# A change to a kernel

A Trainium2 kernel in Tile for eight cores. Each change is traced through the code before it is run; then its result is given, and at the end why.

## The inputs

From the reference program:

~~~python
kernel_name = 'mk_recurrent_d1_jaxref_r4_818ee7'
_drawn_inputs = setup_float32
def setup_float32(seed: int=0):
    np.random.seed(seed)
    _w = jnp.asarray
    def _L0_attn_setup():
        import jax, jax.numpy as jnp
        import numpy as np
        THETA_BASE = 10000.0
        def _rope_tables(head_dim, seq_len):
            inv_freq = 1.0 / THETA_BASE ** (jnp.arange(0, head_dim, 2, dtype=jnp.float32) / head_dim)
            pos = jnp.arange(seq_len, dtype=jnp.float32)
            angles = pos[:, None] * inv_freq[None, :]
            angles = jnp.concatenate([angles, angles], axis=1)
            return (jnp.cos(angles), jnp.sin(angles))
        def _apply_rope(x, cos, sin):
            hd = x.shape[-1]
            x1, x2 = (x[..., :hd // 2], x[..., hd // 2:])
            rotated = jnp.concatenate([-x2, x1], axis=-1)
            return x * cos + rotated * sin
        key = jax.random.key(0)
        ks = jax.random.split(key, 5)
        b, s, d = (2, 512, 256)
        x = jax.random.normal(ks[0], (b, s, d), dtype=jnp.float32)
        scale = 1.0 / np.sqrt(d)
        W_q = jax.random.normal(ks[1], (d, d), dtype=jnp.float32) * scale
        W_k = jax.random.normal(ks[2], (d, d), dtype=jnp.float32) * scale
        W_v = jax.random.normal(ks[3], (d, d), dtype=jnp.float32) * scale
        W_o = jax.random.normal(ks[4], (d, d), dtype=jnp.float32) * scale
        return {'x': x, 'W_q': W_q, 'W_k': W_k, 'W_v': W_v, 'W_o': W_o}
    _L0_attn_in = _L0_attn_setup()
    def _L0_ffn_setup():
        import jax, jax.numpy as jnp
        import numpy as np
        DIM = 256
        MLP_MULT = 4
        NUM_EXPERTS = 8
        EXPERT_HIDDEN = MLP_MULT * DIM // NUM_EXPERTS
        key = jax.random.key(0)
        k_x, k_r, k_fc, k_pj = jax.random.split(key, 4)
        x = jax.random.normal(k_x, (4, 1024, DIM), dtype=jnp.float32)
        w_router = jax.random.normal(k_r, (NUM_EXPERTS, DIM), dtype=jnp.float32) * (1.0 / np.sqrt(DIM))
        w_fc = jax.random.normal(k_fc, (NUM_EXPERTS, EXPERT_HIDDEN, DIM), dtype=jnp.float32) * (1.0 / np.sqrt(DIM))
        w_proj = jax.random.normal(k_pj, (NUM_EXPERTS, DIM, EXPERT_HIDDEN), dtype=jnp.float32) * (1.0 / np.sqrt(EXPERT_HIDDEN))
        return {'x': x, 'w_router': w_router, 'w_fc': w_fc, 'w_proj': w_proj}
    _L0_ffn_in = _L0_ffn_setup()
    _d = {'L0_attn_x': _L0_attn_in['x'], 'L0_attn_W_q': _L0_attn_in['W_q'], 'L0_attn_W_k': _L0_attn_in['W_k'], 'L0_attn_W_v': _L0_attn_in['W_v'], 'L0_attn_W_o': _L0_attn_in['W_o'], 'L0_ffn_w_router': _L0_ffn_in['w_router'], 'L0_ffn_w_fc': _L0_ffn_in['w_fc'], 'L0_ffn_w_proj': _L0_ffn_in['w_proj']}
    _x0 = _d['L0_attn_x']
    _d['L0_attn_x'] = jax.random.normal(jax.random.fold_in(jax.random.key(0), 1), (16, 1024, 256), dtype=_x0.dtype)
    del _x0
    return _d
def setup_float32(seed=0):
    import zlib
    import numpy as np
    out = dict(_drawn_inputs(seed))
    spreads = {}
    factors = {}
    for name, (base, spread) in spreads.items():
        noise = np.random.default_rng([zlib.crc32(name.encode()), seed]).standard_normal(out[name].shape)
        drawn = base * np.exp(spread * noise) if base else spread * noise
        out[name] = jnp.asarray(drawn.astype(out[name].dtype))
    for name, factor in factors.items():
        out[name] = (out[name] * factor).astype(out[name].dtype)
    return out
def setup_inputs():
    return {k: jnp.asarray(v).astype(jnp.bfloat16) for k, v in setup_float32(0).items()}
~~~

## The kernel

This version passes the check below. Lines that stand in the diff are not repeated here, as marked.

~~~python
import numpy as np
import ml_dtypes
from concourse import mybir, bass
from concourse.libnrt import get_dma_mask_from_physical, PhysicalAddress, logical_to_physical_core_id
ET = mybir.EngineType
ALU = mybir.AluOpType
AF = mybir.ActivationFunctionType
AX = mybir.AxisListType
bf = mybir.dt.bfloat16
f32 = mybir.dt.float32
i32 = mybir.dt.int32
P = 128
BIG = 1.0e30
SAFE_NORM = 240.0
def input_shard_spec():
    return {"L0_attn_x": (("core_a", "core_b", "hbm"), None, None)}
def _tables():
    pos = np.arange(1024, dtype=np.float32)
    inv = (1.0 / 10000.0 ** (np.arange(0, 16, 2, dtype=np.float32) / 16)).astype(np.float32)
    row = np.arange(P) % 16
    ang = (pos[None, :] * inv[row % 8][:, None]).astype(np.float32)
    cos = np.cos(ang)
    sin = np.sin(ang) * np.where(row < 8, -1.0, 1.0)[:, None]
    return np.stack([cos, sin], axis=1).astype(ml_dtypes.bfloat16)
# ... lines 25 to 42 stand in the diff
    c_f = nc.inline_tensor(np.concatenate([eom, thr], axis=1).astype(np.float32), name="cf")
    with (
        tc.sbuf_pool(name="cst", bufs=1) as cp,
        tc.sbuf_pool(name="wk", bufs=2) as wk,
        tc.sbuf_pool(name="esp", bufs=10) as esp,
        tc.psum_pool(name="ps_sc", bufs=3) as ps_sc,
        tc.psum_pool(name="ps_ad", bufs=1) as ps_ad,
        tc.psum_pool(name="ps_fl", bufs=1) as ps_fl,
# ... lines 51 to 106 stand in the diff
                if state["h"] == 0:
                    state["t"] = ps_sc.tile([P, 2, 512], f32, name="sc")
                a = state["t"][:, state["h"]]
                state["h"] ^= 1
                return a
            t = ps_fl.tile([P, 512], f32, name="fl")
# ... lines 113 to 217 stand in the diff
            m3 = wk.tile([32, 32], f32, name="m3")
            V.transpose(out=m3[:], in_=m2[:])
            m4 = wk.tile([1, 1], f32, name="m4")
# ... lines 221 to 230 stand in the diff
            V.tensor_scalar(out=mr[:], in0=mr[:], scalar1=1.0 / 256.0, scalar2=None, op0=ALU.mult)
            w32 = wk.tile([8, 256], f32, name="w32")
            V.tensor_scalar(out=w32[:], in0=wrn[:], scalar1=mr[:], scalar2=None, op0=ALU.subtract)
            hl = wk.tile([32, 256], bf, name="hl")
            V.tensor_copy(out=hl[0:8], in_=w32[:])
            lo = wk.tile([8, 256], bf, name="lo")
            V.tensor_tensor(out=lo[:], in0=w32[:], in1=hl[0:8], op=ALU.subtract)
            for n, s in enumerate((hl[0:8], lo[:])):
                for k in range(2):
                    pt = bps()
                    T.transpose(pt[:, 0:8], s[:, k * 128:k * 128 + 128], ident[0:8, 0:8])
                    V.tensor_copy(out=wrc[:, k, n * 8:n * 8 + 8], in_=pt[:, 0:8])
        def router():
            p = fps()
            for t in range(16):
                for k in range(2):
                    T.matmul(p[:, t * 16:t * 16 + 16], xT[:, k, t * 128:t * 128 + 128], wrc[:, k], start=(t == 0 and k == 0), stop=(k == 1), skip_group_check=True)
            lg = wk.tile([P, 16, 8], f32, name="lg")
            l2 = wk.tile([P, 16, 16], f32, name="l2")
            V.tensor_copy(out=l2[:], in_=p[:, 0:256].rearrange("p (t e) -> p t e", e=16))
            V.tensor_tensor(out=lg[:], in0=l2[:, :, 0:8], in1=l2[:, :, 8:16], op=ALU.add)
            mx = wk.tile([P, 16], f32, name="mx")
            V.reduce_max(out=mx[:], in_=lg[:], axis=AX.X)
            seen = wk.tile([P, 16], f32, name="seen")
            V.memset(seen[:], 1.0)
            for e in range(8):
                ge = wk.tile([P, 16], f32, name="ge")
                V.tensor_tensor(out=ge[:], in0=lg[:, :, e], in1=mx[:], op=ALU.is_ge)
                V.tensor_tensor(out=ge[:], in0=ge[:], in1=seen[:], op=ALU.mult)
                V.tensor_copy(out=oh[:, :, e], in_=ge[:])
                V.tensor_tensor(out=seen[:], in0=seen[:], in1=ge[:], op=ALU.subtract)
            pt = bps()
            for t in range(8):
                T.transpose(pt[0:8, t * 128:t * 128 + 128], oh[:, t], ident)
            V.tensor_copy(out=ohT[:, 0:1024], in_=pt[0:8, :])
            pt = bps()
            for t in range(8):
# ... lines 268 to 286 stand in the diff
            ck = slice(c * 512, c * 512 + 512)
            if e == 0:
                OBc[c] = cp.tile([P, 8, 512], bf, name="OB")
                for ee in range(8):
# ... lines 291 to 297 stand in the diff
            V.tensor_scalar(out=l[:], in0=hm[:], scalar1=0.0, scalar2=-0.75, op0=ALU.min, op1=ALU.mult)
            V.tensor_tensor(out=l[:], in0=l[:], in1=hm[:], op=ALU.add)
            if e == 0:
                gt[c] = cp.tile([P, 8, 512], bf, name="gt")
            V.tensor_tensor(out=gt[c][:, e], in0=l[:], in1=hm[:], op=ALU.mult)
        def ffn_o(c, hf):
            p = fps()
            for tt in range(2):
                t = 2 * hf + tt
# ... lines 307 to 315 stand in the diff
        def scores(b, i, m, e, pr):
            diag = pr == i
            n = 384 if diag else 512
            q0 = b * 1024 + i * 256
            res = []
            tiles = [ps_sc.tile([P, 2, 512], f32, name="sc") for _ in range(2)]
            for kb in range(2):
                for j in range(4):
                    rows = slice(32 * j, 32 * j + 32)
                    k0 = b * 1024 + (2 * pr + kb) * 128
                    o = tiles[j // 2][:, j % 2]
                    if kb == 1 and diag:
                        T.matmul(o[:, 256:384], kE[rows, e, m, k0:k0 + 128], qT[rows, m, q0 + 128:q0 + 256], start=False, stop=True, skip_group_check=True)
                    else:
                        T.matmul(o[:, kb * 256:kb * 256 + 256], kE[rows, e, m, k0:k0 + 128], qT[rows, m, q0:q0 + 256], start=(kb == 0), stop=True, skip_group_check=True)
            for u in range(2):
                es = esp.tile([P, 2, 512], bf, name="es")
                S.activation(out=es[:, :, 0:n], in_=tiles[u][:, :, 0:n], func=AF.Exp, scale=0.25)
                if diag:
                    a = es[:, :, 0:512].rearrange("p u (s q) -> p u s q", s=2)[:, :, :, 0:128]
                    G.affine_select(out=a, in_=a, pattern=[[0, 2], [0, 2], [1, 128]], compare_op=ALU.is_ge, fill=0.0, base=0, channel_multiplier=-1)
                res.append(es)
            return res
# ... lines 339 to 359 stand in the diff
            for tt in range(2):
# ... lines 361 to 373 stand in the diff
                if r == 0:
                    if slot == 0:
                        cc.wait_entry_barrier(synchronizes=[recv[:, :, :, :, :]])
                    tot = sum(bin(get_dma_mask_from_physical(logical_to_physical_core_id((arm.logical + k) % 128, arm.node_id_4), me)).count("1") for k in range(1, 8))
                    cc.wait_inc(cc.sems[slot], tot, acquire=[recv[g]])
                    nc.sync.dma_start(out=of2[1:8, g], in_=recv[g].rearrange("r t p d -> r (t p d)"))
# ... lines 380 to 386 stand in the diff
            iot = big1[:, 0]
            G.iota(iot, pattern=[[1, 1024]], base=0, channel_multiplier=0, allow_small_or_imprecise_dtypes=True)
            for b in range(2):
                with tc.For_i(0, 8, 1) as qi:
                    qs = wk.tile([P, 2, P], bf, name="qs")
                    V.tensor_copy(out=qs[:], in_=qT[:, :, bass.ds(qi * 128 + b * 1024, 128)])
                    th = wk.tile([P, 1], f32, name="thr")
# ... lines 394 to 400 stand in the diff
                            ac = ps_ad.tile([P, 512], f32, name="ad")
                            for e in range(2):
                                sc = ps_sc.tile([P, 2, 512], f32, name="sc")
                                for hf in range(2):
                                    T.matmul(sc[:, hf], qs[rows, m], kE[rows, e, m, b * 1024 + hf * 512:b * 1024 + hf * 512 + 512], start=True, stop=True)
                                big2 = cp.tile([P, 2, 1024], f32, name="OB")
                                sm, ex = big2[:, 0], big2[:, 1]
                                V.tensor_tensor(out=sm, in0=sc[:].rearrange("p a c -> p (a c)"), in1=msk, op=ALU.add)
                                mx = wk.tile([P, 1], f32, name="smx")
                                V.reduce_max(out=mx[:], in_=sm, axis=AX.X)
                                V.tensor_scalar(out=mx[:], in0=mx[:], scalar1=-0.25, scalar2=None, op0=ALU.mult)
                                den = wk.tile([P, 1], f32, name="den")
                                V.memset(den[:], 0.0)
                                S.activation(out=ex, in_=sm, func=AF.Exp, bias=mx[:], scale=0.25, accum_out=den[:])
# ... lines 415 to 455 stand in the diff
                fill.append(lambda c=c, e=e: ffn_h(c, e))
            for hf in range(2):
                fill.append(lambda c=c, hf=hf: ffn_o(c, hf))
        pos = [0]
        lim = [n_b0]
        def pop(k):
            for _ in range(k):
# ... lines 463 to 494 stand in the diff
        fv = nc.values_load(flag[0:1, 0:1], min_val=0, max_val=1)
        with tc.If(fv > 0):
            slow()
        with tc.collective(replica_groups=[list(range(8))], shared_outs=[recv[:, :, :, :, :]], sems=8) as cc:
            slot = [0]
# ... lines 500 to 513 stand in the diff
~~~

## The check

Each version is built for the chip and then run in the instruction-level simulator with its race detector on. The run must end, and the outputs must be finite and agree with the reference within bounds. A version can fail by a data race, a semaphore race, a deadlock, NaN or inf, wrong values, a read of memory that it has not written, or a refusal by the build. The simulator fills memory that was never written with NaN and refuses most reads of bytes that still belong to an earlier tile. Tile gives a tile its slot at its first write; tiles of one tag take their slots in the order in which the code first writes them, while other ready work may be reordered; a deadlock over slots is found when the kernel is built.

## Change 1, to the kernel above

~~~diff
--- before.py
+++ after.py
@@ -25,18 +25,16 @@
 def kernel(tc, ins, outs):
     nc = tc.nc
     V, G, S, T = nc.vector, nc.gpsimd, nc.scalar, nc.tensor
-    x = ins["L0_attn_x"][:, :, :].flatten_outer_dims().rearrange("(t p) d -> p t d", p=P)
+    xf = ins["L0_attn_x"][:, :, :].flatten_outer_dims()
+    x = xf.rearrange("(t p) d -> p t d", p=P)
     of = outs[0][:, :, :].flatten_outer_dims().rearrange("(r g t p) d -> r g p t d", r=8, g=8, p=P)
     of2 = outs[0][:, :, :].flatten_outer_dims().rearrange("(r g t) d -> r g (t d)", r=8, g=8)
     c_tab = nc.inline_tensor(_tables(), name="ctab")
-    ident_np = np.eye(P, dtype=np.float32).astype(ml_dtypes.bfloat16)
-    c_id = nc.inline_tensor(ident_np, name="cid")
+    ident_np = np.eye(P, dtype=np.float32)
     col = np.arange(P)
     nb = (col[:, None] // 16 == (np.arange(32)[None, :] // 4)).astype(np.float32)
-    eo = np.zeros((P, 2, 32), np.float32)
-    eo[:, 0, :16] = 1.0
-    eo[:, 1, 16:] = 1.0
-    consts = np.concatenate([ident_np.astype(np.float32), nb, eo.reshape(P, 64)], axis=1).astype(ml_dtypes.bfloat16)
+    sel = (col[:, None] == 32 * np.arange(4)[None, :] + 16).astype(np.float32)
+    consts = np.concatenate([ident_np, nb, sel], axis=1).astype(ml_dtypes.bfloat16)
     c_all = nc.inline_tensor(consts, name="call")
     eom = np.stack([(col % 32 < 16), (col % 32 >= 16)], axis=1).astype(np.float32)
     thr = (np.arange(P)[:, None] + 128.0 * (np.arange(16)[None, :] % 8)).astype(np.float32)
@@ -51,56 +49,47 @@
         tc.tile_pool(name="dr", bufs=1, space=bass.MemoryType.DRAM) as dr,
     ):
         xs = cp.tile([P, 16, 256], bf, name="xs")
+        xn = cp.tile([P, 16, 256], bf, name="xn")
+        xnT = cp.tile([P, 2, 2048], bf, name="xnT")
         xT = cp.tile([P, 2, 2048], bf, name="xT")
         tab = cp.tile([P, 2, 1024], bf, name="tab")
-        cons = cp.tile([P, 224], bf, name="cons")
+        cons = cp.tile([P, 164], bf, name="cons")
         cf = cp.tile([P, 18], f32, name="cf")
-        ident, nbl = cons[:, 0:128], cons[:, 128:160]
-        eow = cons[:, 160:224].rearrange("p (a c) -> p a c", a=2)
+        ident, nbl, sel4 = cons[:, 0:128], cons[:, 128:160], cons[:, 160:164]
         wq = cp.tile([P, 3, 2, 256], bf, name="wq")
-        wo = cp.tile([P, 2, 256], bf, name="wo")
-        wc = cp.tile([P, 3, 2, 256], bf, name="wc")
+        wo4 = cp.tile([P, 2, 2, 256], bf, name="wo4")
         wrot = cp.tile([P, 2, 2, 256], bf, name="wrot")
-        wfn = cp.tile([P, 8, 256], bf, name="wfn")
-        wpn = cp.tile([P, 2, 8, 128], bf, name="wpn")
         w1 = cp.tile([P, 2, 8, 128], bf, name="w1")
         w2 = cp.tile([P, 8, 256], bf, name="w2")
         wrn = cp.tile([8, 256], bf, name="wrn")
         wrc = cp.tile([P, 2, 16], bf, name="wrc")
-        onesd = cp.tile([P, P], bf, name="onesd")
-        ones1 = cp.tile([P, P], bf, name="ones1")
         qT = cp.tile([P, 2, 2048], bf, name="qT")
         kE = cp.tile([P, 2, 2, 2048], bf, name="kE")
         Vt = cp.tile([P, 16, 16, 32], bf, name="Vt")
-        ctx = cp.tile([P, 2, 2048], bf, name="ctx")
-        ctxS = cp.tile([P, 2, 1024], bf, name="ctxS")
-        r_f = cp.tile([P, 16], f32, name="r_f")
-        r2h = cp.tile([P, 16], f32, name="r2h")
+        ctx = cp.tile([P, 2, 2, 2048], bf, name="ctx")
+        ctxS = cp.tile([P, 2, 2, 1024], bf, name="ctxS")
         oh = cp.tile([P, 16, 8], bf, name="oh")
         ohT = cp.tile([8, 2048], bf, name="ohT")
         U = cp.tile([P, 16, 256], bf, name="U")
-        mxs = cp.tile([32, 4], f32, name="mxs")
+        st6 = cp.tile([P, 16, 6], f32, name="st6")
+        mv = cp.tile([P, 16, 2], f32, name="mv")
+        r_f = cp.tile([P, 16], f32, name="r_f")
+        mxs = cp.tile([32, 8], f32, name="mxs")
         flag = cp.tile([1, 1], i32, name="flag")
-        fin = cp.tile([P, 8, 2, 256], bf, name="fin")
         recv = nc.dram_tensor("recv", [8, 7, 2, P, 256], bf)
         ohD = dr.tile([8, 2048], bf, name="ohD")
-        for c in range(4):
-            nc.sync.dma_start(out=xs[:, 4 * c:4 * c + 4], in_=x[:, 4 * c:4 * c + 4])
-            if c == 0:
-                nc.scalar.dma_start(out=cons[:], in_=c_all[:, :])
-                for n, w in enumerate(("L0_attn_W_q", "L0_attn_W_k", "L0_attn_W_v")):
-                    nc.scalar.dma_start(out=wq[:, n], in_=ins[w][:, :].rearrange("(k p) d -> p k d", p=P))
-                nc.scalar.dma_start(out=tab[:], in_=c_tab[:, :, :])
-                nc.sync.dma_start(out=cf[:], in_=c_f[:, :])
-        nc.sync.dma_start(out=wo[:], in_=ins["L0_attn_W_o"][:, :].rearrange("(k p) d -> p k d", p=P))
-        nc.sync.dma_start(out=wrn[:], in_=ins["L0_ffn_w_router"][:, :])
-        nc.sync.dma_start(out=wfn[:], in_=ins["L0_ffn_w_fc"][:, :, :].rearrange("e p d -> p e d"))
-        for k in range(2):
-            nc.sync.dma_start(out=wpn[:, k], in_=ins["L0_ffn_w_proj"][:, k * 128:(k + 1) * 128, :].rearrange("e p h -> p e h"))
-        V.memset(onesd[:], 1.0 / 256.0)
-        V.memset(ones1[:], 1.0)
-        G.memset(Vt[:], 0.0)
-        G.memset(ctxS[:], 0.0)
+        nc.sync.dma_start(out=xs[:, 0:2], in_=x[:, 0:2])
+        nc.scalar.dma_start(out=cons[:], in_=c_all[:, :])
+        for n, w in enumerate(("L0_attn_W_q", "L0_attn_W_k")):
+            nc.scalar.dma_start(out=wq[:, n], in_=ins[w][:, :].rearrange("(k p) d -> p k d", p=P))
+        nc.sync.dma_start(out=xs[:, 2:4], in_=x[:, 2:4])
+        nc.sync.dma_start(out=tab[:, :, 0:512], in_=c_tab[:, :, 0:512])
+        nc.sync.dma_start(out=wq[:, 2], in_=ins["L0_attn_W_v"][:, :].rearrange("(k p) d -> p k d", p=P))
+        nc.sync.dma_start(out=cf[:], in_=c_f[:, :])
+        nc.sync.dma_start(out=xs[:, 4:8], in_=x[:, 4:8])
+        nc.sync.dma_start(out=tab[:, :, 512:1024], in_=c_tab[:, :, 512:1024])
+        nc.sync.dma_start(out=xs[:, 8:16], in_=x[:, 8:16])
+        G.memset(Vt[:, 0:4], 1.0)
         state = {"pre": True, "t": None, "h": 0}
         def fps(dt=f32, shape=(P, 512)):
             if state["pre"]:
@@ -113,105 +102,102 @@
             return t[:]
         def bps():
             return fps().bitcast(bf)
-        for n in range(3):
-            mp = fps()
+        def rotw(n):
+            src = wq[:, n].rearrange("p k (h t e) -> p k h t e", t=2, e=8)
+            dst = wrot[:, n].rearrange("p k (h t e) -> p k h t e", t=2, e=8)
             for k in range(2):
-                T.matmul(mp[:, 0:256], onesd[:], wq[:, n, k], start=(k == 0), stop=(k == 1))
-            for k in range(2):
-                V.tensor_tensor(out=wc[:, n, k], in0=wq[:, n, k], in1=mp[:, 0:256], op=ALU.subtract)
-            if n < 2:
-                src = wc[:, n].rearrange("p k (h t e) -> p k h t e", t=2, e=8)
-                dst = wrot[:, n].rearrange("p k (h t e) -> p k h t e", t=2, e=8)
-                for k in range(2):
-                    for t in range(2):
-                        G.tensor_copy(out=dst[:, k, :, t], in_=src[:, k, :, 1 - t])
-        st6 = cp.tile([P, 16, 6], f32, name="st6")
-        mv = cp.tile([P, 16, 2], f32, name="mv")
-        def load_T(c):
-            for hf in range(2):
-                pt = bps()
-                for tt in range(2):
-                    t = 4 * c + 2 * hf + tt
-                    for k in range(2):
-                        T.transpose(pt[:, k * 256 + tt * 128:k * 256 + tt * 128 + 128], xs[:, t, k * 128:k * 128 + 128], ident)
-                o = xT[:, :, (4 * c + 2 * hf) * 128:(4 * c + 2 * hf + 2) * 128]
-                src = pt[:, 0:512].rearrange("p (k t) -> p k t", k=2)
-                if hf == 0:
-                    S.copy(out=o, in_=src)
-                else:
-                    V.tensor_copy(out=o, in_=src)
-        def stats(c):
-            sl = slice(4 * c, 4 * c + 4)
-            for t in range(4 * c, 4 * c + 4):
+                for t in range(2):
+                    G.tensor_copy(out=dst[:, k, :, t], in_=src[:, k, :, 1 - t])
+        def ln(a, b):
+            sl = slice(a, b)
+            n = b - a
+            for t in range(a, b):
                 V.bn_stats(out=st6[:, t], in_=xs[:, t])
+            for t in range(a, b):
                 V.bn_aggr(out=mv[:, t], in_=st6[:, t])
-            v = wk.tile([P, 4], f32, name="v")
-            y = wk.tile([P, 4], f32, name="y")
-            a = wk.tile([P, 4], f32, name="a")
+            v = wk.tile([P, n], f32, name="v%d" % n)
+            y = wk.tile([P, n], f32, name="y%d" % n)
+            q = wk.tile([P, n], f32, name="a%d" % n)
+            sh = wk.tile([P, n], i32, name="sh%d" % n)
             V.tensor_scalar(out=v[:], in0=mv[:, sl, 1], scalar1=1e-5, scalar2=None, op0=ALU.add)
-            sh = wk.tile([P, 4], i32, name="sh")
             V.tensor_scalar(out=sh[:], in0=v[:].bitcast(i32), scalar1=1, scalar2=None, op0=ALU.arith_shift_right)
             V.tensor_scalar(out=y[:].bitcast(i32), in0=sh[:], scalar1=-1.0, scalar2=1597463007.0, op0=ALU.mult, op1=ALU.add)
             for it in range(3):
-                V.tensor_tensor(out=a[:], in0=y[:], in1=y[:], op=ALU.mult)
-                V.scalar_tensor_tensor(out=a[:], in0=a[:], scalar=-0.5, in1=v[:], op0=ALU.mult, op1=ALU.mult)
+                V.tensor_tensor(out=q[:], in0=y[:], in1=y[:], op=ALU.mult)
+                V.scalar_tensor_tensor(out=q[:], in0=q[:], scalar=-0.5, in1=v[:], op0=ALU.mult, op1=ALU.mult)
                 dst = r_f[:, sl] if it == 2 else y[:]
-                V.scalar_tensor_tensor(out=dst, in0=a[:], scalar=1.5, in1=y[:], op0=ALU.add, op1=ALU.mult)
-            V.scalar_tensor_tensor(out=r2h[:, sl], in0=r_f[:, sl], scalar=0.5, in1=r_f[:, sl], op0=ALU.mult, op1=ALU.mult)
-        rt = {}
-        def rtab(c):
-            dg = wk.tile([P, 4, P], bf, name="dg")
-            for j in range(4):
-                V.tensor_scalar(out=dg[:, j], in0=ident, scalar1=r_f[:, 4 * c + j:4 * c + j + 1], scalar2=None, op0=ALU.mult)
-            rp = fps()
-            T.matmul(rp, ones1[:], dg[:].rearrange("p a b -> p (a b)"), start=True, stop=True)
-            t = wk.tile([P, 2, 512], bf, name="rt")
-            p0 = (c % 2) * 512
-            for j in range(2):
-                V.tensor_tensor(out=t[:, j], in0=rp, in1=tab[:, j, p0:p0 + 512], op=ALU.mult)
-            rt[c] = t
-        def qk(c, n, m):
-            ck = slice(c * 512, c * 512 + 512)
+                V.scalar_tensor_tensor(out=dst, in0=q[:], scalar=1.5, in1=y[:], op0=ALU.add, op1=ALU.mult)
+            for t in range(a, b):
+                V.tensor_scalar(out=xn[:, t], in0=xs[:, t], scalar1=mv[:, t, 0:1], scalar2=r_f[:, t:t + 1], op0=ALU.subtract, op1=ALU.mult)
+        def trans_pe(a, eng):
+            pt = bps()
+            for tt in range(2):
+                for k in range(2):
+                    T.transpose(pt[:, k * 256 + tt * 128:k * 256 + tt * 128 + 128], xn[:, a + tt, k * 128:k * 128 + 128], ident)
+            o = xnT[:, :, a * 128:a * 128 + 256]
+            src = pt[:, 0:512].rearrange("p (k t) -> p k t", k=2)
+            if eng is S:
+                S.copy(out=o, in_=src)
+            else:
+                V.tensor_copy(out=o, in_=src)
+        def trans_dma(a, b):
+            for t in range(a, b):
+                nc.sync.dma_start_transpose(out=xnT[:, :, t * 128:t * 128 + 128], in_=xn[:, t])
+        def qk(t0, w, n, m, hold):
+            ck = slice(t0, t0 + w)
+            p0 = t0 % 1024
             tt = wk.tile([P, 2, 512], bf, name="tt")
-            for j, w in enumerate((wc[:, n], wrot[:, n])):
+            def half(j, p):
+                wt = (wq if j == 0 else wrot)[:, n]
+                for k in range(2):
+                    T.matmul(p, wt[:, k, m * 128:m * 128 + 128], xnT[:, k, ck], start=(k == 0 and (w == 512 or j == 0)), stop=(k == 1), skip_group_check=True)
+            def fin():
+                a, b = tt[:, 0, 0:w], tt[:, 1, 0:w]
+                if n == 0:
+                    V.tensor_tensor(out=qT[:, m, ck], in0=a, in1=b, op=ALU.add)
+                    sq_src = qT[:, m, ck]
+                else:
+                    kk = wk.tile([P, 512], bf, name="kk")
+                    V.tensor_tensor(out=kk[:, 0:w], in0=a, in1=b, op=ALU.add)
+                    for e in range(2):
+                        kmask(out=kE[:, e, m, ck], in0=kk[:, 0:w], scalar1=cf[:, e:e + 1], scalar2=None, op0=ALU.mult)
+                    sq_src = kk[:, 0:w]
+                sq = wk.tile([P, 512], bf, name="sq%d%d" % (n, m))
+                G.tensor_tensor(out=sq[:, 0:w], in0=sq_src, in1=sq_src, op=ALU.mult)
+                hold.append(sq)
+            kmask = V.tensor_scalar if t0 < 512 else G.tensor_scalar
+            if w == 256:
+                def run():
+                    p = fps()
+                    half(0, p[:, 0:256])
+                    half(1, p[:, 256:512])
+                    V.tensor_tensor(out=tt[:, :, 0:256], in0=p.rearrange("p (a c) -> p a c", a=2), in1=tab[:, :, p0:p0 + 256], op=ALU.mult)
+                    fin()
+                return [run]
+            def run_j(j):
                 p = fps()
+                half(j, p)
+                V.tensor_tensor(out=tt[:, j], in0=p, in1=tab[:, j, p0:p0 + 512], op=ALU.mult)
+                if j == 1:
+                    fin()
+            return [lambda: run_j(0), lambda: run_j(1)]
+        def vv(a):
+            p = fps()
+            for tt in range(2):
                 for k in range(2):
-                    T.matmul(p, w[:, k, m * 128:m * 128 + 128], xT[:, k, ck], start=(k == 0), stop=(k == 1))
-                V.tensor_tensor(out=tt[:, j], in0=p, in1=rt[c][:, j], op=ALU.mult)
-            if n == 0:
-                V.tensor_tensor(out=qT[:, m, ck], in0=tt[:, 0], in1=tt[:, 1], op=ALU.add)
-                sq_src = qT[:, m, ck]
-            else:
-                kk = wk.tile([P, 512], bf, name="kk")
-                V.tensor_tensor(out=kk[:], in0=tt[:, 0], in1=tt[:, 1], op=ALU.add)
-                for e in range(2):
-                    V.tensor_scalar(out=kE[:, e, m, ck], in0=kk[:], scalar1=cf[:, e:e + 1], scalar2=None, op0=ALU.mult)
-                sq_src = kk[:]
-            sq = wk.tile([P, 512], bf, name="sq%d%d" % (n, m))
-            G.tensor_tensor(out=sq[:], in0=sq_src, in1=sq_src, op=ALU.mult)
-            return sq
-        def vv(c):
-            for hf in range(2):
-                p = fps()
-                for tt in range(2):
-                    t = 4 * c + 2 * hf + tt
-                    for k in range(2):
-                        T.matmul(p[:, tt * 256:tt * 256 + 256], xT[:, k, t * 128:t * 128 + 128], wc[:, 2, k], start=(k == 0 and tt == 0),
-                                 stop=(k == 1), skip_group_check=True)
-                for tt in range(2):
-                    t = 4 * c + 2 * hf + tt
-                    for e in range(2):
-                        V.tensor_scalar(out=Vt[:, t].rearrange("p (h a) c -> p h a c", a=2)[:, :, e, e * 16:e * 16 + 16],
-                                        in0=p[:, tt * 256:tt * 256 + 256].rearrange("p (h a c) -> p h a c", a=2, c=16)[:, :, e],
-                                        scalar1=r_f[:, t:t + 1], scalar2=None, op0=ALU.mult)
-        def norm(c, sqs):
+                    T.matmul(p[:, tt * 256:tt * 256 + 256], xnT[:, k, (a + tt) * 128:(a + tt) * 128 + 128], wq[:, 2, k], start=(k == 0 and tt == 0),
+                             stop=(k == 1), skip_group_check=True)
+            V.tensor_copy(out=Vt[:, a:a + 2, :, 0:16].rearrange("p t h c -> p (t h) c"), in_=p.rearrange("p (h c) -> p h c", c=16))
+        ncol = [0]
+        def norm(w, sqs):
             p = fps()
             for n, s in enumerate(sqs):
-                T.matmul(p[0:32], nbl, s[:], start=(n == 0), stop=(n == 3))
-            V.reduce_max(out=mxs[:, c:c + 1], in_=p[0:32], axis=AX.X)
+                T.matmul(p[0:32, 0:w], nbl, s[:, 0:w], start=(n == 0), stop=(n == 3))
+            V.reduce_max(out=mxs[:, ncol[0]:ncol[0] + 1], in_=p[0:32, 0:w], axis=AX.X)
+            ncol[0] += 1
         def mkflag():
             m1 = wk.tile([32, 1], f32, name="m1")
-            V.reduce_max(out=m1[:], in_=mxs[:], axis=AX.X)
+            V.reduce_max(out=m1[:], in_=mxs[:, 0:ncol[0]], axis=AX.X)
             m2 = wk.tile([32, 32], f32, name="m2")
             V.memset(m2[:], 0.0)
             V.tensor_copy(out=m2[:, 0:1], in_=m1[:])
@@ -221,10 +207,6 @@
             V.reduce_max(out=m4[:], in_=m3[0:1, :], axis=AX.X)
             V.tensor_scalar(out=m4[:], in0=m4[:], scalar1=SAFE_NORM, scalar2=-1.0, op0=ALU.is_le, op1=ALU.mult)
             V.tensor_scalar(out=flag[:], in0=m4[:], scalar1=1.0, scalar2=None, op0=ALU.add)
-        def chunk(c):
-            load_T(c)
-            stats(c)
-            rtab(c)
         def router_w():
             mr = wk.tile([8, 1], f32, name="mr")
             V.reduce_sum(out=mr[:], in_=wrn[:], axis=AX.X)
@@ -268,19 +250,6 @@
                 T.transpose(pt[0:8, t * 128:t * 128 + 128], oh[:, 8 + t], ident)
             V.tensor_copy(out=ohT[:, 1024:2048], in_=pt[0:8, :])
             nc.sync.dma_start(out=ohD[:], in_=ohT[:])
-        def ffn_w(e):
-            sm = wk.tile([P, 6], f32, name="fs")
-            ma = wk.tile([P, 2], f32, name="fm")
-            V.bn_stats(out=sm[:], in_=wfn[:, e])
-            V.bn_aggr(out=ma[:], in_=sm[:])
-            wb = wk.tile([P, 256], bf, name="wb")
-            V.tensor_scalar(out=wb[:], in0=wfn[:, e], scalar1=ma[:, 0:1], scalar2=None, op0=ALU.subtract)
-            pt = bps()
-            for k in range(2):
-                T.transpose(pt[:, k * 128:k * 128 + 128], wb[:, k * 128:k * 128 + 128], ident)
-                T.transpose(pt[:, 256 + k * 128:256 + k * 128 + 128], wpn[:, k, e], ident)
-            V.tensor_copy(out=w1[:, :, e], in_=pt[:, 0:256].rearrange("p (k h) -> p k h", k=2))
-            V.tensor_copy(out=w2[:, e], in_=pt[:, 256:512])
         gt = {}
         OBc = {}
         def ffn_h(c, e):
@@ -291,7 +260,7 @@
                     nc.sync.dma_start(out=OBc[c][:, ee], in_=ohD[ee:ee + 1, ck].to_broadcast([P, 512]))
             p = fps()
             for k in range(2):
-                T.matmul(p, w1[:, k, e], xT[:, k, ck], start=(k == 0), stop=(k == 1))
+                T.matmul(p, w1[:, k, e], xnT[:, k, ck], start=(k == 0), stop=(k == 1))
             hm = wk.tile([P, 512], bf, name="hm")
             V.tensor_tensor(out=hm[:], in0=p, in1=OBc[c][:, e], op=ALU.mult)
             l = wk.tile([P, 512], bf, name="l")
@@ -307,9 +276,7 @@
                 for e in range(8):
                     T.matmul(p[:, tt * 256:tt * 256 + 256], gt[c][:, e, t * 128:t * 128 + 128], w2[:, e], start=(tt == 0 and e == 0), stop=(e == 7), skip_group_check=True)
             fs = wk.tile([P, 2, 256], bf, name="fsb")
-            for tt in range(2):
-                t = 4 * c + 2 * hf + tt
-                V.tensor_scalar(out=fs[:, tt], in0=p[:, tt * 256:tt * 256 + 256], scalar1=r2h[:, t:t + 1], scalar2=None, op0=ALU.mult)
+            V.tensor_scalar(out=fs[:].rearrange("p a d -> p (a d)"), in0=p, scalar1=0.5, scalar2=None, op0=ALU.mult)
             th = wk.tile([P, 2, 256], bf, name="th")
             S.activation(out=th[:], in_=fs[:], func=AF.Tanh)
             V.scalar_tensor_tensor(out=U[:, 4 * c + 2 * hf:4 * c + 2 * hf + 2], in0=th[:], scalar=1.0, in1=fs[:], op0=ALU.add, op1=ALU.mult)
@@ -339,21 +306,33 @@
         def av(ad, b, i, m, e, pr, es, first, last):
             diag = pr == i
             for kb in range(2):
-                for which in range(2):
-                    for j in range(4):
-                        o = ad[32 * j:32 * j + 32]
-                        if kb == 1 and diag:
-                            rhs = es[j // 2][:, j % 2, 256:384]
-                            oo = o[:, which * 256 + 128:which * 256 + 256]
-                        else:
-                            rhs = es[j // 2][:, j % 2, kb * 256:kb * 256 + 256]
-                            oo = o[:, which * 256:which * 256 + 256]
-                        lhs = eow[:, e] if which else Vt[:, b * 8 + 2 * pr + kb, m * 8 + 2 * j + e]
-                        T.matmul(oo, lhs, rhs, start=(first and kb == 0 and which == 0), stop=(last and kb == 1), skip_group_check=True, tile_position=(0, 32 * j))
+                for j in range(4):
+                    o = ad[32 * j:32 * j + 32]
+                    if kb == 1 and diag:
+                        rhs = es[j // 2][:, j % 2, 256:384]
+                        oo = o[:, e * 256 + 128:e * 256 + 256]
+                    else:
+                        rhs = es[j // 2][:, j % 2, kb * 256:kb * 256 + 256]
+                        oo = o[:, e * 256:e * 256 + 256]
+                    T.matmul(oo, Vt[:, b * 8 + 2 * pr + kb, m * 8 + 2 * j + e], rhs, start=(first and kb == 0), stop=(last and kb == 1),
+                             skip_group_check=True, tile_position=(0, 32 * j))
         def evac(ad, b, i, m):
-            rec = wk.tile([P, 256], f32, name="rec")
-            V.reciprocal(out=rec[:], in_=ad[:, 256:512])
-            V.tensor_tensor(out=ctx[:, m, b * 1024 + i * 256:b * 1024 + i * 256 + 256], in0=ad[:, 0:256], in1=rec[:], op=ALU.mult)
+            X = wk.tile([P, 512], bf, name="X")
+            V.tensor_copy(out=X[:], in_=ad[:])
+            R = wk.tile([P, 16], bf, name="R")
+            def st1():
+                p = fps()
+                for q in range(4):
+                    T.matmul(p[:, q * 4:q * 4 + 4], X[:, q * 128:q * 128 + 128], sel4, start=(q == 0), stop=True, skip_group_check=True)
+                with nc.allow_low_precision("softmax denominators"):
+                    V.reciprocal(out=R[:], in_=p[:, 0:16])
+            def st2():
+                p = fps()
+                for q in range(4):
+                    T.matmul(p[:, q * 128:q * 128 + 128], R[:, q * 4:q * 4 + 4].unsqueeze(2).to_broadcast([P, 4, 32]), ident, start=(q == 0), stop=True, skip_group_check=True)
+                V.tensor_tensor(out=ctx[:, m, :, b * 1024 + i * 256:b * 1024 + i * 256 + 256], in0=p.rearrange("p (e q) -> p e q", e=2),
+                                in1=X[:].rearrange("p (e q) -> p e q", e=2), op=ALU.mult)
+            return [st1, st2]
         def out_grp(cc, slot, b, i):
             g = b * 4 + i
             p = fps()
@@ -361,13 +340,13 @@
                 t0 = g * 256 + tt * 128
                 srcs = [(ctx, t0)] + ([(ctxS, t0 - 1024)] if b == 1 else [])
                 for n, (cs, o) in enumerate(srcs):
-                    for m in range(2):
-                        T.matmul(p[:, tt * 256:tt * 256 + 256], cs[:, m, o:o + 128], wo[:, m], start=(tt == 0 and n == 0 and m == 0),
-                                 stop=(n == len(srcs) - 1 and m == 1), skip_group_check=True)
+                    for me in range(4):
+                        T.matmul(p[:, tt * 256:tt * 256 + 256], cs[:, me // 2, me % 2, o:o + 128], wo4[:, me // 2, me % 2], start=(tt == 0 and n == 0 and me == 0),
+                                 stop=(n == len(srcs) - 1 and me == 3), skip_group_check=True)
             w = wk.tile([P, 2, 256], bf, name="w")
             V.tensor_tensor(out=w[:], in0=p.rearrange("p (t d) -> p t d", t=2), in1=U[:, 2 * g:2 * g + 2], op=ALU.mult)
-            V.tensor_tensor(out=fin[:, g], in0=w[:], in1=xs[:, 2 * g:2 * g + 2], op=ALU.add)
-            nc.sync.dma_start(out=of[0, g], in_=fin[:, g])
+            V.tensor_tensor(out=xs[:, 2 * g:2 * g + 2], in0=w[:], in1=xs[:, 2 * g:2 * g + 2], op=ALU.add)
+            nc.sync.dma_start(out=of[0, g], in_=xs[:, 2 * g:2 * g + 2])
             for arm in tc.SwitchCoreId([ET.Pool, ET.SP]):
                 r = arm.logical % 8
                 me = int(arm) % 128
@@ -380,7 +359,7 @@
                 else:
                     ph = logical_to_physical_core_id((arm.logical - r) % 128, arm.node_id_4)
                     pa = PhysicalAddress.from_phys(ph, node_id=arm.node_id_4)
-                    cc.remote_dma(recv[g, r - 1].rearrange("t p d -> p t d"), fin[:, g], remote_sem=cc.sems[slot], pid=pa.pnc,
+                    cc.remote_dma(recv[g, r - 1].rearrange("t p d -> p t d"), xs[:, 2 * g:2 * g + 2], remote_sem=cc.sems[slot], pid=pa.pnc,
                                   routing_id=pa.rid, dma_engine_mask=get_dma_mask_from_physical(me, ph))
         def slow():
             big1 = cp.tile([P, 2, 1024], f32, name="gt")
@@ -394,7 +373,7 @@
                     V.tensor_copy(out=th[:], in_=cf[:, bass.ds(qi + 2, 1)])
                     msk = big1[:, 1]
                     V.tensor_scalar(out=msk, in0=iot, scalar1=th[:], scalar2=-BIG, op0=ALU.is_gt, op1=ALU.mult)
-                    cs = wk.tile([P, 2, P], bf, name="cs")
+                    cs = wk.tile([P, 2, 2, P], bf, name="cs")
                     for m in range(2):
                         for j in range(4):
                             rows = slice(32 * j, 32 * j + 32)
@@ -415,41 +394,80 @@
                                 V.reciprocal(out=den[:], in_=den[:])
                                 pb = wk.tile([P, 1024], bf, name="tt")
                                 V.tensor_scalar(out=pb[:], in0=ex, scalar1=den[:], scalar2=None, op0=ALU.mult)
-                                pT = wk.tile([P, 1024], bf, name="rt")
+                                pT = wk.tile([P, 1024], bf, name="pT")
                                 tp = ps_fl.tile([P, 512], f32, name="fl")
                                 tb = tp[:].bitcast(bf)
                                 for kb in range(8):
                                     T.transpose(tb[:, kb * 128:kb * 128 + 128], pb[:, kb * 128:kb * 128 + 128], ident)
                                 V.tensor_copy(out=pT[:], in_=tb)
                                 for kb in range(8):
-                                    T.matmul(ac[32 * j:32 * j + 32, 0:128], Vt[:, b * 8 + kb, m * 8 + 2 * j + e], pT[:, kb * 128:kb * 128 + 128],
+                                    T.matmul(ac[32 * j:32 * j + 32, e * 128:e * 128 + 128], Vt[:, b * 8 + kb, m * 8 + 2 * j + e], pT[:, kb * 128:kb * 128 + 128],
                                              start=(e == 0 and kb == 0), stop=(e == 1 and kb == 7), tile_position=(0, 32 * j))
-                            V.tensor_copy(out=cs[32 * j:32 * j + 32, m], in_=ac[32 * j:32 * j + 32, 0:128])
+                            V.tensor_copy(out=cs[32 * j:32 * j + 32, m], in_=ac[32 * j:32 * j + 32, 0:256].rearrange("p (e q) -> p e q", e=2))
                     dst = ctx if b == 0 else ctxS
-                    V.tensor_copy(out=dst[:, :, bass.ds(qi * 128, 128)], in_=cs[:])
+                    V.tensor_copy(out=dst[:, :, :, bass.ds(qi * 128, 128)], in_=cs[:])
             V.memset(qT[:, :, 1024:2048], 0.0)
-            V.memset(Vt[:, 8:16], 0.0)
-        chunk(0)
-        sq = [qk(0, n, m) for m in range(2) for n in range(2)]
+            V.memset(Vt[:, 8:16, :, 0:16], 0.0)
+        for n in range(2):
+            rotw(n)
+        ln(0, 2)
+        trans_pe(0, S)
+        hold0 = []
+        for m in range(2):
+            for n in range(2):
+                for f in qk(0, 256, n, m, hold0):
+                    f()
         vv(0)
-        norm(0, sq)
+        ln(2, 4)
+        def late_loads():
+            for m in range(2):
+                for e in range(2):
+                    for j in range(4):
+                        r0 = (m * 8 + 2 * j + e) * 16
+                        nc.sync.dma_start(out=wo4[32 * j:32 * j + 16, m, e], in_=ins["L0_attn_W_o"][r0:r0 + 16, :])
+            nc.sync.dma_start(out=wrn[:], in_=ins["L0_ffn_w_router"][:, :])
+            nc.sync.dma_start_transpose(out=xT[:], in_=xf)
+            nc.sync.dma_start_transpose(out=w1[:].rearrange("p k e h -> p k (e h)"), in_=ins["L0_ffn_w_fc"][:, :, :].flatten_outer_dims())
+            nc.sync.dma_start_transpose(out=w2[:].rearrange("p e d -> p (e d)").unsqueeze(1), in_=ins["L0_ffn_w_proj"][:, :, :].flatten_outer_dims())
+        G.memset(wo4[:], 0.0)
         state["pre"] = False
         fill = []
-        for c in range(1, 4):
+        need = {}
+        hold1 = []
+        fill.append(lambda: trans_pe(2, V))
+        for m in range(2):
+            for n in range(2):
+                fill += qk(256, 256, n, m, hold1)
+        fill.append(lambda: vv(2))
+        need[(0, 1)] = len(fill)
+        def rest(c):
+            fill.append(lambda: G.memset(Vt[:, 4 * c:4 * c + 4], 1.0))
+            fill.append(lambda: (ln(4 * c, 4 * c + 4), trans_dma(4 * c, 4 * c + 4)))
+        def proj(c):
             hold = []
-            fill.append(lambda c=c: load_T(c))
-            fill.append(lambda c=c: stats(c))
-            fill.append(lambda c=c: rtab(c))
             for m in range(2):
                 for n in range(2):
-                    fill.append(lambda c=c, n=n, m=m, hold=hold: hold.append(qk(c, n, m)))
-            fill.append(lambda c=c: vv(c))
-            fill.append(lambda c=c, hold=hold: norm(c, hold))
+                    fill.extend(qk(512 * c, 512, n, m, hold))
+            for a in range(4 * c, 4 * c + 4, 2):
+                fill.append(lambda a=a: vv(a))
+            return hold
+        rest(1)
+        fill.append(late_loads)
+        fill.append(lambda: norm(256, hold0))
+        fill.append(lambda: norm(256, hold1))
+        h = proj(1)
+        need[(0, 2)] = len(fill)
+        fill.append(lambda h=h: norm(512, h))
+        rest(2)
+        rest(3)
+        fill.append(lambda: G.memset(ctxS[:], 0.0))
+        fill.append(router_w)
+        h = proj(2)
+        fill.append(lambda h=h: norm(512, h))
+        h = proj(3)
+        fill.append(lambda h=h: norm(512, h))
         fill.append(mkflag)
-        fill.append(router_w)
         fill.append(router)
-        for e in range(8):
-            fill.append(lambda e=e: ffn_w(e))
         n_b0 = len(fill)
         for c in range(4):
             for e in range(8):
@@ -463,32 +481,40 @@
                 if pos[0] < lim[0]:
                     fill[pos[0]]()
                     pos[0] += 1
-        def attention(b, order, per, need):
-            pend = []
-            def flush(keep):
+        LAG = 2
+        def attention(b, order, quota, done=None):
+            pend, due = [], []
+            step = [0]
+            def retire(keep):
                 while len(pend) > keep:
-                    a = pend.pop(0)
-                    av(*a[0])
-                    if a[1]:
-                        evac(*a[1])
+                    args, ev = pend.pop(0)
+                    av(*args)
+                    if ev:
+                        for k, f in enumerate(evac(*ev)):
+                            due.append((step[0] + 1 + k, f))
+                        if done and ev[3] == 1:
+                            due.append((step[0] + 3, lambda i=ev[2]: done(i)))
+            def run_due(all=False):
+                while due and (all or due[0][0] <= step[0]):
+                    due.pop(0)[1]()
             for i in order:
-                while pos[0] < need.get(i, 0):
+                while pos[0] < need.get((b, i), 0):
                     pop(1)
                 for m in range(2):
                     ad = ps_ad.tile([P, 512], f32, name="ad")
-                    ql = [(pr, e) for pr in range(i + 1) for e in range(2)]
+                    ql = [(pr, e) for pr in range(i, -1, -1) for e in range(2)]
                     for n, (pr, e) in enumerate(ql):
                         es = scores(b, i, m, e, pr)
                         last = n == len(ql) - 1
                         pend.append(((ad, b, i, m, e, pr, es, n == 0, last), (ad, b, i, m) if last else None))
-                        flush(1)
-                        pop(per)
-                yield i
-                if b == 1 or i == order[-1]:
-                    flush(0)
-            flush(0)
-        for i in attention(0, [0, 1, 2, 3], 1, {2: 9}):
-            pass
+                        retire(LAG)
+                        run_due()
+                        pop(quota[i])
+                        step[0] += 1
+            retire(0)
+            run_due(True)
+        ENG = {ET.PE, ET.Activation, ET.DVE, ET.Pool}
+        attention(0, [0, 1, 2, 3], {0: 2, 1: 2, 2: 1, 3: 1})
         while pos[0] < n_b0:
             pop(1)
         lim[0] = len(fill)
@@ -500,14 +526,11 @@
             def og(b, i):
                 out_grp(cc, slot[0], b, i)
                 slot[0] += 1
-            prev = None
-            for i in attention(1, [3, 2, 1, 0], 2, {}):
-                if prev is None:
+            def done(i):
+                if i == 3:
                     while pos[0] < len(fill):
                         pop(1)
                     for k in range(4):
                         og(0, k)
-                else:
-                    og(1, prev)
-                prev = i
-            og(1, prev)
+                og(1, i)
+            attention(1, [3, 2, 1, 0], {3: 2, 2: 2, 1: 1, 0: 0}, done)
~~~

### Trace

1. Inventory, in diff order.
 - Constants: `sel` [128,4] replaces `eo`; `cons` becomes 164 columns.
 - Tiles: `xn`, `xnT`, `wo4` are new; `ctx` and `ctxS` gain an e axis; `wc`, `wfn`, `wpn`, `fin`, `r2h` and the ones tiles go.
 - Loads are split; `Vt[:, 0:4]` is set to 1.0.
 - `ln`, `trans_pe`, `trans_dma`, `qk` as closures, `vv`, `norm` with `ncol`; `ffn_w` is removed.
 - `av` uses one matmul per (kb, j), with e choosing the half of `ad`; `evac` becomes a copy plus st1 and st2.
 - `out_grp` contracts four (m, e) blocks and works in place on `xs`.
 - `slow` is adapted; the fill list is rebuilt; `attention` gets LAG, `due` and `done`.

2. Does SBUF still hold it? Bytes per partition, rounded to 32.
 - cst: four 8192 tiles are 32768; tab 4096, cons 352, cf 96, wq 3072, wo4 2048, wrot 2048, w1 and w2 8192, wrn 512, wrc 64: 53248. qT 8192, kE 16384, Vt 16384, ctx 16384, ctxS 8192: 118784. oh 256, ohT 4096, U 8192, st6 384, mv 128, r_f 64, mxs 32, flag 32: 131968. gt and OB: 148352.
 - wk per buffer: eight small ln tags 256, tt 2048, kk 1024, sq 4096, m1 to m4 320, router_w 2080, router 1728, hm/l/fsb/th/w 5120, X and R 1056, slow's qs/thr/cs/smx/den/pT 3680: 21408, doubled 42816.
 - esp: 10 × 2048 = 20480.
 - Total 211648. The Trainium skill's SBUF page gives about 208 KiB usable. The listed tiles fit by about 1,200 bytes.

3. PSUM flags in `qk`, width 256. j=0,k=0 has start and clears the bank's bits. j=1 has start false on columns 256:512, whose bits are clear, so k=0 overwrites and k=1 adds. The PSUM page states this per bank and quadrant rule. At width 512 each half gets its own `fps()` with `start` at k=0. `vv` uses the same scheme with `k == 0 and tt == 0`.

4. `av`: does e=1, which never has start, add onto stale data? The order is now `range(i, -1, -1)`, so n=0 is diagonal, e=0. Its kb=0 matmul for each j has start and clears the bank in quadrant j. It writes columns 0:256; kb=1 adds at 128:256. Then e=1,kb=0 writes 256:512 with clear bits and overwrites. Later pairs add. All 512 columns by 128 partitions exist before `V.tensor_copy(out=X[:], in_=ad[:])`, even for i=0.

5. Who fills the 32 columns of `Vt`? `G.memset(Vt[:, 0:4], 1.0)` covers tiles 0 to 3, and `rest(c)` tiles 4c to 4c+3 before `vv`. `vv` writes only 0:16; its (t h) merge is sound because 16 × 32 = 512. Rows 32j+16 of `ad` are therefore sums of es.

6. `evac` shapes. st1: out[q, j] = X[32j+16, q], with `sel` one at row 32j+16. Four q blocks fill 16 columns, only q=0 with start, and 0:16 alone is read. st2: stationary R broadcast [P,4,32] is 128 columns, moving `ident`, so out[32j+c, q] = R[q, j]. The blocks q=0,1 belong to e=0 and 2,3 to e=1, matching `rearrange("p (e q)")`. The product takes one PSUM and one SBUF input. The bf16 reciprocal sits under `allow_low_precision`. Its rounding is a few tenths of a percent, small beside bf16 outputs.

7. Do rows 16:32 of each group spoil the output? They hold about 1.0 in `ctx`. `G.memset(wo4[:], 0.0)` precedes `late_loads`, which fills only rows 32j to 32j+15 from head m*8+2j+e. Those rows contribute zero, and head order agrees with `Vt`'s index.

8. Closures and slots. `qk` calls `wk.tile` for tt when the list is built, but first writes follow fill order, and each tt finishes before the next but one. sq tags have two buffers: hold0 and hold1 occupy both, and both `norm(256, ...)` entries precede proj(1). Thereafter each norm follows its proj. The columns of mxs used are five, and mkflag reads exactly `0:ncol[0]`.

9. First reads of projections. The prologue covers tokens 0:256 for i=0. i=0 makes four steps of two pops, eight; `need[(0, 1)]` is 6. `need[(0, 2)]` covers proj(1), tokens 512:1024, for i=2 and 3. Everything to n_b0 is popped before b=1. `late_loads` is entry 8, ahead of `router` (xT) and of the FFN (w1, w2).

10. Transposes. `xf` [2048,256] into [128,2,2048]; w_fc [1024,256] into [128,2,1024]; w_proj [2048,128] into [128,1,2048]; `xn[:, t]` [128,256] into [128,2,128]. Products match, dtype is two bytes, destinations are SBUF, and all go on the SP queue, which is HWDGE (SP or ACT), as the DMA page requires of the plain form. How the builder treats a three-dimensional destination is not printed. All are issued on the SP queue, so two streams do not arise.

11. Lag and buffers. pend reaches three entries, six es tiles of ten. `ad` has one slot; the X copy is emitted at retirement, before the next group's first av. X has two buffers. At i=0 of b=1, an X is written two steps after the last; st2 of the older runs in that same step, so the third X always follows it. At the end, due holds (d+1) done, (d+1), (d+2), (d+2), (d+3), (d+4), in order. `done` for i comes after both m's st2.

12. `done(3)` empties the fill list (40 FFN entries, 32 popped by then at most), so U is ready; slots then run 0 to 7 as g = 0..3, 7..4. `xs` written in place has no later reader except the two DMAs.

13. FFN algebra: xn is normalised, so relu-like squaring gives r² by itself, and 0.5 replaces r2h. w1 needs no mean removal. The router keeps raw xT with centred weights, and its argmax does not depend on r.

14. `slow`: e=1 writes columns 128:256 with no start and no `skip_group_check`. The bank's bits were cleared by e=0, so values are right; the group opened at e=0 closes only at e=1,kb=7. Whether a group check looks by bank is not printed. The branch needs a norm above 240; 16 unit-variance terms stay well below, so it is traced but skipped. Zeroing only `0:16` keeps the ones, hence non-zero denominators.

15. Weighing: no ordering, initialisation or value fault was found. The riskiest new accesses are the DMA transposes with split destinations, which the matching shapes support, and the SBUF margin of about 1,200 bytes. Should the forecast be wrong, a build refusal over those is the likeliest cause. A pass is expected.

Verdict before the run: it passes the check (chance of passing: 75 in 100).

### Result

The version was refused by the build.

~~~text
AssertionError: matmul: the stationary operand (lhsT) lowers to [[16, 128], [1, 4], [0, 32]], which must be a [K, M] pattern with exactly one free dimension (got 3 dims including the partition dim); slice or rearrange lhsT so its free dims merge (the compiler back end: "RHS AP can only have one free dimension")
~~~

## Trying a fix

The message refuses the stationary operand of st2's matmul, `R[:, q * 4:q * 4 + 4].unsqueeze(2).to_broadcast([P, 4, 32])`. In its lowering, `[16, 128]` is the partition dimension of the 16-column tile `R`; `[1, 4]` walks the heads j and `[0, 32]` repeats each. A unit step and a zero step cannot merge into one run of 128. Change 1 added this line in `evac`; step 6 counted 128 columns but not dimensions. The repair stores each reciprocal 32 times, so that a plain slice gives 128 contiguous columns. The narrow reciprocal stays. A new tag of two 1024-byte buffers would need 2048 bytes against step 2's margin of about 1,200, so the expanded tile shares `pT`, which only `slow` uses. The other printed stationary operands have one free dimension.

~~~diff
--- before.py
+++ after.py
@@ -321,4 +321,5 @@
             V.tensor_copy(out=X[:], in_=ad[:])
             R = wk.tile([P, 16], bf, name="R")
+            RB = wk.tile([P, 512], bf, name="pT")
             def st1():
                 p = fps()
@@ -327,8 +328,9 @@
                 with nc.allow_low_precision("softmax denominators"):
                     V.reciprocal(out=R[:], in_=p[:, 0:16])
+                V.tensor_copy(out=RB[:].rearrange("p (a c) -> p a c", c=32), in_=R[:].unsqueeze(2).to_broadcast([P, 16, 32]))
             def st2():
                 p = fps()
                 for q in range(4):
-                    T.matmul(p[:, q * 128:q * 128 + 128], R[:, q * 4:q * 4 + 4].unsqueeze(2).to_broadcast([P, 4, 32]), ident, start=(q == 0), stop=True, skip_group_check=True)
+                    T.matmul(p[:, q * 128:q * 128 + 128], RB[:, q * 128:q * 128 + 128], ident, start=(q == 0), stop=True, skip_group_check=True)
                 V.tensor_tensor(out=ctx[:, m, :, b * 1024 + i * 256:b * 1024 + i * 256 + 256], in0=p.rearrange("p (e q) -> p e q", e=2),
                                 in1=X[:].rearrange("p (e q) -> p e q", e=2), op=ALU.mult)
~~~

Column q*128+32j+c of `RB` holds R[q*4+j], so each slice has one free dimension and the same values. Each st2 precedes the next st1, and `run_due(True)` ends every use before `slow`, so two `pT` buffers suffice at no extra space. The first DMA transposes and `late_loads` are traced before the refused st2, so their calls were accepted. The thin SBUF margin, later lowering and races remain unproved; a pass is somewhat likelier than not. Chance of passing: 64 in 100.

The patched version passed the check.

The run confirms that copied reciprocals make a legal operand and that the values agree; the patched version was not run on a chip. The patch cures the fault. It keeps the narrow reciprocal but adds a Vector copy before `st2`'s matmuls. Pool could make that copy, since both tiles lie in SBUF. By step 14's estimate `slow` is skipped, so sharing `pT` with it was built but probably not executed.

## Why change 1 failed

The message is the source of the rule. Two free dimensions merge only if the outer step equals the inner step times the inner count; here that product is zero while the heads advance by one element. Before the change, `evac` divided elementwise with no matmul, and `av` took the plain slices `eow[:, e]` and `Vt[...]`, each one run of 32, so the rule was met.

On a chip. The build refuses this version, so no program exists and nothing reaches a chip.

The trace in hindsight. Step 6 reached the deciding line and passed it: "stationary R broadcast [P,4,32] is 128 columns". It counted elements and assumed that a broadcast view is acceptable as a stationary operand. The other stationary operands that the change adds are plain slices such as `X[:, q * 128:q * 128 + 128]`, so this one stood out.

Step 15 named the DMA transposes and the SBUF margin as the likeliest refusals. The split-destination transposes stand unchanged in the patched version, and its tiles take no more space by step 2's count, so neither was a fault.

Step 12 miscounted. Its "32 popped by then at most" stops at the end of i=3. The last pair of i=3 is step 15 and retires at step 17 with LAG 2, and `done(3)` falls due at step 20. Sixteen steps at two pops plus four of i=2 at two make 40, so all FFN entries are already popped. The conclusion that U is ready is unaffected.

Step 14 also miscounted: "16 unit-variance terms" counts one head of one `sq` tile. `norm` accumulates four `sq` tiles into the same rows of `p`, so each value compared with 240 sums 64 squares, about 64 on average. That still leaves a wide margin, so the estimate that `slow` is skipped stands.

To carry over. When a change feeds a matmul a broadcast or reshaped view as its stationary operand, write the view out as step and count pairs and check that the free dimensions merge into one. A zero-step inner dimension under a stepped outer one does not merge, whatever the column total.
